# A change to a kernel

A Trainium2 kernel in raw Bass. Each change is traced through the code before it is run; then its result is given, and at the end why.

## The inputs

The reference program's inputs, by name, type and shape:

~~~text
x: float32 [100000, 128]
src: int32 [25000]
dst: int32 [25000]
edge_attr_50: float32 [25000, 50]
edge_weight: float32 [25000]
L0_gnn_W_n2m: float32 [128, 64]
L0_gnn_W_edge: float32 [50, 64]
L0_gnn_W_q: float32 [64, 64]
L0_gnn_b_q: float32 [64]
L0_gnn_W_k: float32 [64, 64]
L0_gnn_b_k: float32 [64]
L0_gnn_W_v: float32 [64, 64]
L0_gnn_b_v: float32 [64]
L0_gnn_W_e: float32 [64, 64]
L0_gnn_W_skip: float32 [64, 64]
L0_gnn_b_skip: float32 [64]
L0_gnn_W_beta: float32 [192, 1]
L0_gnn_W_m2n: float32 [64, 128]
L1_gnn_w1: float32 [128, 128]
L1_gnn_w2: float32 [128, 128]
L1_gnn_b: float32 [128]
~~~

## The kernel

This version passes the check below. Parts that the changes do not touch are left out, as marked.

~~~python
from contextlib import ExitStack
import concourse.bass as bass
from concourse import mybir
F32 = mybir.dt.float32
BF16 = mybir.dt.bfloat16
I32 = mybir.dt.int32
ALU = mybir.AluOpType
ACT = mybir.ActivationFunctionType
AX_X = mybir.AxisListType.X
P = 128
D = 128
DM = 64
R = 50
H = 4
C = DM // H
NJ = 4
GN = NJ * P
U = 4
EPS = 1e-5
TOP = 88.0
FAR = 1e38
LEAD = 60.0
NZ = 3
NP = 1
PADDED, FILLS, FILL_E, DROPS, R_O, DSTEPS, ROWS = range(1, 8)
QSCALE = 1.0 / C ** 0.5
def wait(eng, sem, value):
    if not (isinstance(value, int) and value <= 0):
        eng.wait_ge(sem, value)
def live(k, lag, n):
    return not isinstance(k, int) or 0 <= k - lag < n
def back(k, u, it, lag):
    return k - lag, (u - lag) % U, it + (u - lag) // U
def uses(n, slot):
    return -(-(n - slot) // U)
def run_steps(eng, n, lag, step):
    first, whole = max(1, -(-lag // U)), (n - 1) // U
    for k in range(first * U):
        step(k, k % U, k // U)
    with eng.Fori(first, whole) as it:
        for u in range(U):
            step(it * U + u, u, it)
    for k in range(whole * U, n + lag):
        step(k, k % U, k // U)
def all_steps(n, lag, step):
    for k in range(n + lag):
        step(k, k % U, k // U)
def gnn_kernel(nc, x, xT, src, dst, ea, eaT, ew, w_n2mT, w_edgeT, w_q, b_q, w_k, b_k, w_v, b_v,
               w_e, w_skip, b_skip, w_beta, w_m2n, w_1, w_2, b_1, out):
    N = x.shape[0]
    E = src.shape[1]
    T = -(-E // (P * U)) * U
    EP = P * T
    G = -(-N // (GN * U)) * U
    assert G == T and G * GN - N < GN and EP - E < T
    VLAST = T - (EP - E)
    T2 = T // 2
    T4 = T // NJ
    G1 = T2 // 2
    GC = G1 + 8
    E1 = 8
    UV = 12
    UZ = 10
    KQ = 2
    TC = T // 4
    SCANS = H + H * C
    h_tab = nc.dram_tensor("h_tab", (N, D), F32, kind="Internal").ap()
    h_two = nc.dram_tensor("h_two", (GC * GN, D), F32, kind="Internal").ap()
    hd_scr = nc.dram_tensor("hd_scr", (T2, P, 2 * D), F32, kind="Internal").ap()
    dst_tab = nc.dram_tensor("dst_s", (EP + 2, 1), I32, kind="Internal").ap()
    ea_s = nc.dram_tensor("ea_s", (EP, R), F32, kind="Internal").ap()
    ea_t = ea_s.rearrange("(p t) r -> p t r", p=P)
    eaT_s = nc.dram_tensor("eaT_s", (T2, R, 2 * P), F32, kind="Internal").ap()
    agg_scr = nc.dram_tensor("agg_scr", (EP, D), F32, kind="Internal").ap()
    agg_pt = agg_scr.rearrange("(p t) d -> p t d", p=P)
    src_tab = nc.dram_tensor("src_s", (E, 1), I32, kind="Internal").ap()
    ew_tab = nc.dram_tensor("ew_s", (E, 1), F32, kind="Internal").ap()
    dst_s, src_s, ew_s = (tab.rearrange("n a -> a n") for tab in (dst_tab, src_tab, ew_tab))
    with ExitStack() as ctx:
        def sb(name, shape, dt=F32):
            return ctx.enter_context(nc.sbuf_tensor(name, shape, dt))
        def sem(name):
            return ctx.enter_context(nc.semaphore(name))
        pt = ctx.enter_context(nc.psum_tensor("pt", [P, 2, 512], F32))
        pk = ctx.enter_context(nc.psum_tensor("pk", [P, 2, 512], F32))
        pd = ctx.enter_context(nc.psum_tensor("pd", [P, 2, NJ, 256], F32))
        pd_bank = pd[:, :, :, :].rearrange("p s (b j) n -> p s b (j n)", b=2)
# ... lines 88 to 91 left out
        val = sb("val", [P, H, C, T])
        alpha = sb("alpha", [P, H, T])
        scan_buf = sb("scan_buf", [P, H * (4 * T + 1)])
        def scan_part(first, n):
            return scan_buf[:, H * first:H * (first + n)].rearrange("p (h t) -> p h t", h=H)
        cexp = scan_part(0, T)
# ... lines 98 to 103 left out
        sidx = sb("sidx", [P, T], I32)
        ring_a = sb("ring_a", [P, U, D])
        ring_b = sb("ring_b", [P, U, D])
        pair = sb("pair", [P, 2, 2 * D])
        carg = pair[:, 0, 0:D]
        ea_in = sb("ea_in", [P, 1, R])
        q_sb = sb("q_sb", [P, 2, DM])
        prod = sb("prod", [P, 2, DM])
        own = sb("own", [P, 5 * D])
        o3 = own[:, 2 * D:4 * D].rearrange("p (i n) -> p i n", i=2)
        xg = sb("xg", [P, U, GN])
        hd_own = own[:, 0:2 * D]
        oT = [ring_b[:, 0, :], ring_b[:, 1, :], own[:, 4 * D:5 * D]]
        mloc = [own[:, 0:2 * (T + 1)].rearrange("p (h t) -> p h t", h=2), sb("mloc_b", [P, 2, T + 1])[:, :, :]]
        decay = own[:, 2 * (T + 1):2 * (T + 1) + H * TC].rearrange("p (h t) -> p h t", h=H)
        hd2 = [ring_a[:, 0:2, :].rearrange("p a f -> p (a f)"), ring_a[:, 2:4, :].rearrange("p a f -> p (a f)"),
               ring_b[:, 2:4, :].rearrange("p a f -> p (a f)"), hd_own]
        stats_b = sb("stats_b", [P, U, 2, 3])
        lv_b = sb("lv_b", [P, U, 2])
        rs_b = sb("rs_b", [P, U, 2])
        nb_b = sb("nb_b", [P, U, 2])
        xgT = scan_buf[:, 0:U * GN].rearrange("p (u n) -> p u n", u=U)
# ... lines 126 to 131 left out
        em = sb("em", [P, 2, NJ])
        ep = sb("ep", [P, 2, NJ])
# ... lines 134 to 138 left out
        def rs_of(ju, i):
            return rs[:, ju, i // 2, i % 2:i % 2 + 1]
        def nb_of(ju, i):
            return nb[:, ju, i // 2, i % 2:i % 2 + 1]
        def mean_of(ju, i):
            return stats[:, ju, i // 2, i % 2, 1:2]
        ident = sb("ident", [P, P])
# ... lines 146 to 149 left out
        r_o = sb("r_o", [P, 2, D + 1])
# ... lines 151 to 178 left out
        CH = EP // 8
# ... lines 180 to 208 left out
        fade = sb("fade", [P, 2 * H])
        carn = prod[:, :, :].rearrange("p a n -> p (a n)")[:, 0:DM + H]
        S = {n: sem(n) for n in (
            "w_in", "pad_in", "ea_cp", "ea_cp2", "z_cp", "edge_in", "setup", "ident", "wprod", "wcopy",
            "rows_in", "issued", "drop_in", "checked", "ordered",
            "g_all", "g_iota", "g_rank", "ranked", "g_one", "g_ea", "g_out", "g_back", "g_turn",
            "t_a", "xsT_a", "kv_a", "q_a", "v_a", "pr_a", "al_a",
            "mm_d1", "cl_d1", "em_d1", "ep_d1", "be_d1", "pre_d1", "bn_d1", "lv_d1", "rs_d1", "nb_d1", "na_d1",
            "piece_a", "log_a", "sc", "sc_pe", "sc_act",
            "os_b1", "t_b1", "oT_b1", "mm_b1", "cl_b1", "em_b1", "xb_b1", "ep_b1", "be_b1", "pre_b1", "bn_b1",
            "lv_b1", "rs_b1", "h_b1", "na_b1",
            "h_cp", "agg_b2", "run_b2", "skip_c", "agg_st", "x_in", "x_sc", "t_d2", "hT_d2", "mm_d2", "u_d2", "bn_d2", "lv_d2", "rs_d2", "out_d2", "na_d2",
            "t_c", "tc_c", "mm_c", "u_c", "bn_c", "lv_c", "rs_c", "z_c")}
        ring = {n: [sem(f"{n}{u}") for u in range(U)] for n in (
            "xsd_in", "xg_in", "xgT_in", "h_st",
            "hd_st", "h_sc", "hg_in", "z_st", "hd_in")}
        last = T // U * 16
        ring["ea_in"] = [sem(f"ea_in{i}") for i in range(2)]
        UG = 6
        hs_in = [sem(f"hs_in{i}") for i in range(UG)]
        n0 = N - GN
        def node0(g):
            return n0 if isinstance(g, int) and g == G - 1 else g * GN
        def rows_of(tab, g):
            b = node0(g)
            if isinstance(b, int):
                return tab[b:b + GN, :].rearrange("(p j) f -> p (j f)", j=NJ)
            return tab[bass.ds(b, GN), :].rearrange("(p j) f -> p (j f)", j=NJ)
        def store_group(eng, tab, st, j, ju):
            if isinstance(j, int) and j == G - 1:
                for q in range(U):
                    eng.wait_ge(ring[st][q], last - (16 if q == ju else 0))
            eng.dma_start(rows_of(tab, j), hout[ju]).then_inc(ring[st][ju], 16)
        val_row = val[:, :, :, :].rearrange("p h c t -> p (h c t)")
        hv_in = [sem(f"hv_in{i}") for i in range(UV)]
        z_sc = [sem(f"z_sc{i}") for i in range(UZ)]
        def z_rows(q):
            i = UV + q % UZ
            return val_row[:, i * GN:(i + 1) * GN]
        def h_rows(g):
            if g < G1:
                return xg[:, g % U, :]
            i = (g - G1) % UV
            return val_row[:, i * GN:(i + 1) * GN]
        def h_sem(g):
            return ring["hg_in"][g % U] if g < G1 else hv_in[(g - G1) % UV]
        def h_uses(g):
            return 16 * (g // U + 1) if g < G1 else 16 * ((g - G1) // UV + 1)
        def bank_of(g):
            return (g - G1 + 1) % 2 if g >= G1 else 0
        block = ctx.enter_context(nc.Block())
        @block.sync
        def _(sp):
            sp.wait_ge(S["setup"], PADDED)
            sp.dma_start(dst_s[0:1, 0:1], pad_i[0:1, P - 1:P]).then_inc(S["pad_in"], 16)
            sp.dma_start(dst_s[0:1, 1:E + 1], dst).then_inc(S["pad_in"], 16)
            sp.dma_start(dst_s[0:1, E + 1:EP + 2], pad_i[0:1, 0:EP + 1 - E]).then_inc(S["pad_in"], 16)
            sp.wait_ge(S["setup"], FILL_E)
            sp.dma_start(s_int[0:P - 1, :], src[0:1, 0:(P - 1) * T].rearrange("a (p t) -> (a p) t", t=T))\
                .then_inc(S["edge_in"], 16)
# ... lines 269 to 281 left out
            sp.wait_ge(S["setup"], R_O)
            sp.dma_start(r_o[DM:P, 1, :], r_o[0:DM, 0, :]).then_inc(S["rows_in"], 16)
            sp.wait_ge(S["ea_cp"], 16)
            sp.wait_ge(S["ordered"], 1)
            def step_a(k, u, it):
                j = k - 2
                if j >= 0 and j % 2 == 0:
                    if j == 2 * E1:
                        sp.wait_ge(S["ea_cp2"], 16)
                    wait(sp, S["kv_a"], j - 2)
                    sp.dma_start(pair[0:R, j // 2 % 2, :], eaT_s[j // 2, :, :]).then_inc(ring["ea_in"][j // 2 % 2], 16)
                if live(k, 0, T):
                    wait(sp, S["pre_d1"], k - U + 1)
                    sp.dma_start(xg[:, u, :], rows_of(x, k)).then_inc(ring["xg_in"][u], 16)
                    wait(sp, S["mm_d1"], k - U + 1)
                    sp.dma_start(xgT[:, u, :], xT[k, :, :]).then_inc(ring["xgT_in"][u], 16)
            all_steps(T, 2, step_a)
            for q in range(U):
                sp.wait_ge(ring["h_st"][q], last)
            def load_h(g):
                if U <= g < G1:
                    sp.wait_ge(S["u_d2"], g - U + 1)
                elif g >= G1 + UV:
                    sp.wait_ge(S["u_d2"], g - UV + 1)
                if g == G1:
                    sp.wait_ge(S["os_b1"], T2)
                if g == GC:
                    for q in range(U):
                        sp.wait_ge(ring["h_sc"][q], 32 * uses(T2, q))
                sp.dma_start(h_rows(g), rows_of(h_two if g < GC else h_tab, g)).then_inc(h_sem(g), 16)
            for g in range(GC):
                sp.dma_start(rows_of(h_two, g), rows_of(h_tab, g)).then_inc(S["h_cp"], 16)
            sp.wait_ge(S["h_cp"], 16 * GC)
            sp.wait_ge(S["mm_d1"], G)
            sp.wait_ge(S["pre_d1"], G)
# ... lines 317 to 328 left out
            for q in range(U):
                sp.wait_ge(ring["hd_st"][q], 16 * uses(T2, q))
            def store_agg(q):
                sp.wait_ge(S["run_b2"], NJ * q + NJ - 1)
                sp.dma_start(agg_pt[:, NJ * q:NJ * q + NJ, :], agg[:, NJ * q:NJ * q + NJ, :]).then_inc(S["agg_st"], 16)
# ... lines 334 to 350 left out
        def _(gp):
# ... lines 352 to 358 left out
            with gp.If(unsorted > 0):
# ... lines 360 to 404 left out
                with gp.Fori(0, T2) as q:
                    for i in range(2):
# ... lines 407 to 409 left out
                        gp.dma_start(eaT_s[bass.ds(q, 1), :, i * P:(i + 1) * P].rearrange("a r p -> p (a r)"),
                                     ea_in[:, 0, :], allow_slow_non_contiguous=True).then_inc(S["g_turn"], 16)
                        gp.wait_ge(S["g_turn"], q * 64 + (32 * i + 32))
                gp.wait_ge(S["g_back"], 7 * 16)
# ... lines 414 to 417 left out
                u = k % U
                if k >= U:
                    gp.wait_ge(S["t_a"], k - U + 1)
                gp.indirect_dma_start(out=ring_a[:, u, :], out_offset=None, in_=x[:, :],
                                      in_offset=bass.IndirectOffsetOnAxis(ap=gidx[:, k, 0:1], axis=0))\
                    .then_inc(ring["xsd_in"][u], 16)
                gp.indirect_dma_start(out=ring_b[:, u, :], out_offset=None, in_=x[:, :],
                                      in_offset=bass.IndirectOffsetOnAxis(ap=gidx[:, k, 1:2], axis=0))\
                    .then_inc(ring["xsd_in"][u], 16)
            for q in range(U):
                gp.wait_ge(ring["h_st"][q], last)
            gp.wait_ge(S["h_cp"], 16 * GC)
            for k in range(T2):
                u = k % U
                gp.wait_ge(S["h_b1"], k + 1)
                gp.wait_ge(S["na_b1"], k + 1)
                for i in range(2):
                    gp.indirect_dma_start(out=h_tab[:, :],
                                          out_offset=bass.IndirectOffsetOnAxis(ap=sidx[:, 2 * k + i:2 * k + i + 1], axis=0),
                                          in_=hd2[u][:, i * D:(i + 1) * D], in_offset=None, bounds_check=top_row,
                                          oob_is_err=False).then_inc(ring["h_sc"][u], 16)
            for q in range(U):
                gp.wait_ge(ring["h_sc"][q], 32 * uses(T2, q))
            gp.wait_ge(S["t_a"], T)
            gp.wait_ge(S["mm_b1"], T2)
            for q in range(U):
                gp.wait_ge(ring["hd_st"][q], 16 * uses(T2, q))
            for k in range(T):
                if k >= UG:
# ... lines 447 to 453 left out
            def scatter_quad(q):
                gp.wait_ge(S["z_c"], q + 1)
                for i in range(NJ):
                    k = NJ * q + i
                    gp.indirect_dma_start(out=out[:, :],
                                          out_offset=bass.IndirectOffsetOnAxis(ap=sidx[:, k:k + 1], axis=0),
                                          in_=z_rows(q)[:, i * D:(i + 1) * D], in_offset=None, bounds_check=top_row,
                                          oob_is_err=False).then_inc(z_sc[q % UZ], 16)
            for q in range(T4 - 4):
                scatter_quad(q)
            gp.wait_ge(S["agg_st"], 16 * T4)
            gp.indirect_dma_start(out=agg_x, out_offset=None, in_=agg_scr[:, :],
                                  in_offset=bass.IndirectOffsetOnAxis(ap=rows_x[:, 0:1], axis=0))\
                .then_inc(S["x_in"], 16)
            gp.indirect_dma_start(out=h_x, out_offset=None, in_=h_tab[:, :],
                                  in_offset=bass.IndirectOffsetOnAxis(ap=gidx[:, 0, 1:2], axis=0))\
                .then_inc(S["x_in"], 16)
            for q in range(T4 - 4, T4):
                scatter_quad(q)
            gp.wait_ge(S["sc"], 10)
            gp.indirect_dma_start(out=out[:, :],
                                  out_offset=bass.IndirectOffsetOnAxis(ap=rows_x[:, 1:2], axis=0),
                                  in_=z_x, in_offset=None, bounds_check=top_row, oob_is_err=False)\
                .then_inc(S["x_sc"], 16)
        @block.tensor
        def _(pe):
            pe.wait_ge(S["w_in"], 16 * 16)
            pe.matmul(pk[:, 0, 0:3 * DM], n2mT, kvq_w, start=True, stop=True).then_inc(S["wprod"], 1)
            pe.matmul(pk[0:R, 1, 0:DM], edgeT, e_w, start=True, stop=True).then_inc(S["wprod"], 1)
            pe.matmul(pt[0:DM, 0, 0:P], skip_w, n2mT, start=True, stop=True).then_inc(S["wprod"], 1)
            pe.wait_ge(S["wcopy"], 2)
            pe.matmul(pt[:, 1, 0:D + 1], wnsT, r_c[:, :], start=True, stop=True).then_inc(S["wprod"], 1)
            pe.matmul(pd[0:1, 0, 0, 0:D + 1], bskip, r_c[:, :], start=True, stop=True).then_inc(S["wprod"], 1)
            pe.wait_ge(S["wcopy"], 5)
            pe.wait_ge(S["rows_in"], 4 * 16)
            pe.wait_ge(S["ident"], 2)
            for k in range(T + 2):
                if k > 1:
# ... lines 492 to 502 left out
                if k < T:
# ... lines 504 to 509 left out
                    pe.transpose(pt[:, u % 2, 0:P], ring_b[:, u, :], ident[:, :])
                    pe.transpose(pt[:, u % 2, P:2 * P], ring_a[:, u, :], ident[:, :]).then_inc(S["t_a"], 1)
                    pe.wait_ge(ring["xgT_in"][u], 16 * (k // U + 1))
                    if k > 1:
                        pe.wait_ge(S["pre_d1"], k - 1)
                    for b in range(2):
                        pe.matmul(pd[:, u % 2, 2 * b:2 * b + 2, 0:D + 1], ones3[:, :], bias_x2,
                                  start=True, stop=False)
                        for j in (2 * b, 2 * b + 1):
                            mm = pe.matmul(pd[:, u % 2, j, 0:D + 1], xgT[:, u, j * P:(j + 1) * P], w_sx[:, 0:D + 1],
                                           start=False, stop=j % 2 == 1)
                    mm.then_inc(S["mm_d1"], 1)
            pe.wait_ge(S["sc"], 1)
            pe.transpose(pt[0:H, 0, 0:P], sum_a[:, 0:H], ident[:, :])
            pe.transpose(pt[0:H, 0, P:2 * P], sum_b[:, 0:H], ident[:, :]).then_inc(S["sc_pe"], 1)
            pe.wait_ge(S["sc"], 2)
            pe.transpose(pt[:, 1, 0:H], cumT[0:H, 0:P], ident[0:H, 0:H])
            pe.transpose(pt[:, 1, H:2 * H], cumT[0:H, 1:P + 1], ident[0:H, 0:H]).then_inc(S["sc_pe"], 1)
            pe.wait_ge(S["sc"], 4)
            pe.transpose(pt[0:DM + H, 0, 0:P], sum_a[:, 0:DM + H], ident[:, :])
            pe.transpose(pt[0:DM + H, 0, P:2 * P], sum_b[:, 0:DM + H], ident[:, :]).then_inc(S["sc_pe"], 1)
            pe.wait_ge(S["sc"], 5)
            pe.transpose(pt[:, 1, 0:DM + H], cumT[0:DM + H, 0:P], ident[0:DM + H, 0:DM + H]).then_inc(S["sc_pe"], 1)
            pe.wait_ge(S["sc"], 6)
            def b1_turn(k):
                pe.wait_ge(S["os_b1"], k + 1)
                if k > 0:
                    pe.wait_ge(S["oT_b1"], k)
                pe.transpose(pt[:, 1, 0:P], o3[:, k % 2, :], ident[:, :]).then_inc(S["t_b1"], 1)
            def b1_product(j):
                pe.wait_ge(S["oT_b1"], j + 1)
                if j > 1:
                    pe.wait_ge(S["pre_b1"], j - 1)
                for i in range(2):
                    o = pd_bank[:, j % 2, i, 0:2 * D + 1]
                    pe.matmul(o, ones3[:, :], bias3[:, 0:2 * D + 1], start=True, stop=False)
                    pe.matmul(o, xdT_all[:, 2 * j + i, :], w_sx[:, :], start=False, stop=False)
                    mm = pe.matmul(pd_bank[:, j % 2, i, 0:D + 1], oT[j % 3], r_o[:, i, :], start=False, stop=True)
                mm.then_inc(S["mm_b1"], 1)
            def d2_turn(g):
                pe.wait_ge(h_sem(g), h_uses(g))
                if g == G1:
                    pe.wait_ge(S["oT_b1"], T2)
                elif 0 < g <= G1 + 1:
                    pe.wait_ge(S["hT_d2"], g if g < G1 else g - 1)
                elif g > 0:
                    pe.wait_ge(S["hT_d2"], g - 1)
                for i in range(NJ):
                    mm = pe.transpose(pt[:, bank_of(g), i * P:(i + 1) * P], h_rows(g)[:, i * D:(i + 1) * D], ident[:, :])
                mm.then_inc(S["t_d2"], 1)
            def d2_product(g):
                pe.wait_ge(S["hT_d2"], g + 1)
                if g > 1:
                    pe.wait_ge(S["u_d2"], g - 1)
                pe.matmul(pk[:, g % 2, :].rearrange("p (j f) -> p j f", j=NJ), ones3[:, :], bias_z4,
                          start=True, stop=False)
                for i in range(NJ):
                    mm = pe.matmul(pk[:, g % 2, i * D:(i + 1) * D], xgT[:, g % 2, i * P:(i + 1) * P],
                                   w1_sb[:, :], start=False, stop=i == NJ - 1)
                mm.then_inc(S["mm_d2"], 1)
            b1_turn(0)
            b1_turn(1)
# ... lines 572 to 583 left out
            for k in range(T4 + 1):
                if k < T4:
# ... lines 586 to 592 left out
                    for i in range(NJ):
                        mm = pe.transpose(pd_bank[:, u, 1, i * P:(i + 1) * P], agg[:, NJ * k + i, :], ident[:, :])
                    mm.then_inc(S["t_c"], 1)
                if k > 0:
                    j = k - 1
# ... lines 598 to 601 left out
                        pe.wait_ge(S["u_d2"], G)
                    pe.matmul(pk[:, j % 2, :].rearrange("p (j f) -> p j f", j=NJ), ones3[:, :], bias_z4,
                              start=True, stop=False)
                    for i in range(NJ):
                        o = pk[:, j % 2, i * D:(i + 1) * D]
                        pe.matmul(o, xgT[:, j % 2, i * P:(i + 1) * P], w1_sb[:, :], start=False, stop=False)
                        mm = pe.matmul(o, xgT[:, 2 + j % 2, i * P:(i + 1) * P], w2_sb[:, :], start=False,
                                       stop=i == NJ - 1)
                    mm.then_inc(S["mm_c"], 1)
            pe.wait_ge(S["sc"], 7)
            pe.transpose(pt[:, 0, 0:P], run_a, ident[:, :])
            pe.transpose(pt[:, 0, P:2 * P], run_b, ident[:, :]).then_inc(S["sc_pe"], 1)
            pe.wait_ge(S["x_in"], 2 * 16)
            pe.transpose(pt[:, 1, 0:P], h_x, ident[:, :])
            pe.transpose(pt[:, 1, P:2 * P], agg_x, ident[:, :]).then_inc(S["sc_pe"], 1)
            pe.wait_ge(S["sc_act"], 6)
            pe.wait_ge(S["sc"], 8)
            pe.wait_ge(S["u_c"], T4)
            o = pk[:, 0, 0:D]
            pe.matmul(o, ones3[:, :], bias3[:, 2 * D + 1:3 * D + 1], start=True, stop=False)
            pe.matmul(o, hT_x, w1_sb[:, :], start=False, stop=False)
            pe.matmul(o, aggT_x, w2_sb[:, :], start=False, stop=False)
            pe.matmul(o, run_cumT[:, 0:P], w2_sb[:, :], start=False, stop=True).then_inc(S["sc_pe"], 1)
        def inv_std(act, spread, per, log_v, r, mv_sem, lv_sem, rs_sem, j):
            wait(act, mv_sem, j + 1)
            act.activation(log_v, spread, ACT.Ln, bias=eps_c[:, 0:1], scale=per).then_inc(lv_sem, 1)
            wait(act, lv_sem, j + 1)
            act.activation(r, log_v, ACT.Exp, scale=-0.5).then_inc(rs_sem, 1)
        def exp_minus(act, e, logit, sign, cl_sem, em_sem, j):
            act.activation(e, logit, ACT.Relu, bias=top_c[:, 0:1], scale=sign).then_inc(cl_sem, 1)
            wait(act, cl_sem, j + 1)
            act.activation(e, e, ACT.Exp, bias=top_c[:, 0:1], scale=-1.0).then_inc(em_sem, 1)
        eps_c = sb("eps_c", [P, 1])
        top_c = sb("top_c", [P, 1])
        @block.scalar
        def _(act):
# ... lines 638 to 663 left out
            def scale_rows(ju, n, first=0):
                for i in range(first, n):
                    ins = act.activation(hout[ju][:, i * D:(i + 1) * D], hpre[:, ju, i * D:(i + 1) * D],
                                         ACT.Identity, bias=nb_of(ju, i), scale=rs_of(ju, i))
                return ins
            act.wait_ge(S["z_cp"], 16)
            def chunk_exps(c):
                cols = slice(c * TC, (c + 1) * TC)
                act.wait_ge(S["log_a"], c + 1)
                act.activation(decay, decay, ACT.Exp)
                act.activation(alpha[:, :, cols], alpha[:, :, cols], ACT.Exp).then_inc(S["sc_act"], 1)
            def step_a(k, u, it):
# ... lines 676 to 707 left out
                if live(k, 1, T):
                    wait(act, S["lv_d1"], j + 1)
                    act.activation(rs[:, ju, :, :], lv[:, ju, :, :], ACT.Exp, scale=-0.5).then_inc(S["rs_d1"], 1)
                if live(k, 4, T):
                    g, gu, _ = back(k, u, it, 4)
                    wait(act, S["na_d1"], g + 1)
                    store_group(act, h_tab, "h_st", g, gu)
            all_steps(T, 4, step_a)
            chunk_exps(3)
            act.wait_ge(S["sc"], 3)
            act.activation(fade[:, :], fade[:, :], ACT.Exp)
            act.activation(cexp[:, :, :], cexp[:, :, :], ACT.Exp).then_inc(S["sc_act"], 1)
            def b1_evict(k):
                act.wait_ge(S["t_b1"], k + 1)
                if k > 2:
                    act.wait_ge(S["mm_b1"], k - 2)
                act.activation(oT[k % 3], pt[:, 1, 0:P], ACT.Copy).then_inc(S["oT_b1"], 1)
            def b1_gate(j):
                act.wait_ge(S["mm_b1"], j + 1)
                if j > 1:
                    act.wait_ge(S["pre_b1"], j - 1)
                exp_minus(act, em[:, j % 2, 0:2], pd_bank[:, j % 2, :, D], 1.0, S["cl_b1"], S["em_b1"], j)
                act.activation(pair[:, j % 2, :].rearrange("p (i f) -> p i f", i=2),
                               pd_bank[:, j % 2, :, D + 1:2 * D + 1], ACT.Copy).then_inc(S["xb_b1"], 1)
            def b1_rows(j):
                ju = j % U
                act.wait_ge(S["h_b1"], j + 1)
                if j >= U:
                    act.wait_ge(ring["h_sc"][ju], 32 * (j // U))
                    act.wait_ge(ring["hd_st"][ju], 16 * (j // U))
                for i in range(NP):
                    ins = act.activation(hd2[ju][:, i * D:(i + 1) * D], hpre_b[:, ju, i * D:(i + 1) * D],
                                         ACT.Identity, bias=nb_b[:, ju, i:i + 1], scale=rs_b[:, ju, i:i + 1])
                ins.then_inc(S["na_b1"], 1)
            def d2_evict(g):
                act.wait_ge(S["t_d2"], g + 1)
                if g > 1:
                    act.wait_ge(S["mm_d2"], g - 1)
                act.activation(xgT[:, g % 2, :], pt[:, bank_of(g), :], ACT.Copy).then_inc(S["hT_d2"], 1)
            def d2_rows(g):
                act.wait_ge(S["out_d2"], g + 1)
                if g >= U:
                    act.wait_ge(ring["z_st"][g % U], 16 * (g // U))
                scale_rows(g % U, NZ).then_inc(S["na_d2"], 1)
            def d2_store(g):
                act.wait_ge(S["na_d2"], g + 1)
                store_group(act, out, "z_st", g, g % U)
            def d2_spread(g):
                inv_std(act, stats[:, g % U, :, :, 2], 1.0 / D, lv[:, g % U, :, :], rs[:, g % U, :, :],
                        S["bn_d2"], S["lv_d2"], S["rs_d2"], g)
            act.wait_ge(S["sc"], 6)
            b1_evict(0)
            b1_evict(1)
            for s in range(T2 + 3):
                if s < T2:
                    b1_gate(s)
                if s + 2 < T2:
                    b1_evict(s + 2)
                if 0 <= s - 3:
                    b1_rows(s - 3)
# ... lines 768 to 780 left out
            def c_evict(k):
                u = k % 2
                act.wait_ge(S["t_c"], k + 1)
                if k > 1:
                    act.wait_ge(S["mm_c"], k - 1)
                else:
                    act.wait_ge(S["mm_d2"], G - 1 + k)
                act.activation(xgT[:, u, :], pd_bank[:, u, 0, :], ACT.Copy)
                act.activation(xgT[:, 2 + u, :], pd_bank[:, u, 1, :], ACT.Copy).then_inc(S["tc_c"], 1)
            def weigh_rows(t):
                act.wait_ge(hs_in[t % UG], 16 * (t // UG + 1))
                act.activation(agg[:, t, :], agg[:, t, :], ACT.Copy, scale=ew_t[:, t:t + 1]).then_inc(S["agg_b2"], 1)
            for g in range(G1, G + 5):
                if g < G:
# ... lines 795 to 810 left out
                    for t in range(NJ * (k + KQ), min(NJ * (k + KQ + 1), T)):
                        weigh_rows(t)
                if k > 0:
                    j = k - 1
                    inv_std(act, stats[:, j % U, :, :, 2], 1.0 / D, lv[:, j % U, :, :], rs[:, j % U, :, :],
                            S["bn_c"], S["lv_c"], S["rs_c"], j)
            act.wait_ge(S["sc_pe"], 6)
            act.activation(hT_x, pt[:, 1, 0:P], ACT.Copy)
            act.activation(aggT_x, pt[:, 1, P:2 * P], ACT.Copy).then_inc(S["sc_act"], 1)
            act.wait_ge(S["sc"], 9)
            act.activation(lv_x, stats_x[:, 0, 2:3], ACT.Ln, bias=eps_c[:, 0:1], scale=1.0 / D).then_inc(S["sc_act"], 1)
            act.wait_ge(S["sc_act"], 7)
            act.activation(rs_x, lv_x, ACT.Exp, scale=-0.5).then_inc(S["sc_act"], 1)
        @block.vector
        def _(dve):
            chain = [0]
            s_ch = sem("chain")
            def link(ins):
                chain[0] += 1
                ins.then_inc(s_ch, 1)
                dve.wait_ge(s_ch, chain[0])
# ... lines 832 to 916 left out
            def pair_stats(ju, pairs):
                for i in range(pairs):
                    two = hpre[:, ju, 2 * i * D:2 * (i + 1) * D].rearrange("p (j f) -> p f j", j=2)
                    ins = dve.bn_stats(stats[:, ju, i, :, :].rearrange("p j s -> p (j s)"), two)
                return ins
            def neg_mean(ju, pairs):
                return dve.scalar_tensor_tensor(out=nb[:, ju, 0:pairs, :], in0=stats[:, ju, 0:pairs, :, 1],
                                                scalar=-1.0, in1=rs[:, ju, 0:pairs, :], op0=ALU.mult, op1=ALU.mult)
            def normalise(to, pieces, ju, n, first=0):
                for i in range(first, n):
                    ins = dve.tensor_scalar(to(i), pieces(i), mean_of(ju, i), rs_of(ju, i),
                                            ALU.subtract, ALU.mult)
                return ins
            pieces = [0]
            def piece_done(ins):
                pieces[0] += 1
                ins.then_inc(S["piece_a"], 1)
            def last_piece():
                wait(dve, S["piece_a"], pieces[0])
            def local_max(c, h):
                m = mloc[h // 2]
                return dve.tensor_tensor_scan(m[:, h % 2, 1 + c * TC:1 + (c + 1) * TC], far[:, c * TC:(c + 1) * TC],
                                              alpha[:, h, c * TC:(c + 1) * TC],
                                              m[:, h % 2, c * TC:c * TC + 1] if c else -FAR, ALU.add, ALU.max)
            def below_max(c, two):
                a, b = c * TC, (c + 1) * TC
                al = alpha[:, 2 * two:2 * two + 2, a:b]
                dve.tensor_tensor(al, al, mloc[two][:, :, a + 1:b + 1], ALU.subtract)
                return dve.tensor_tensor(decay[:, 2 * two:2 * two + 2, :], mloc[two][:, :, a:b],
                                         mloc[two][:, :, a + 1:b + 1], ALU.subtract)
            def cut_runs(c):
                return dve.tensor_tensor(decay, decay, far[:, c * TC:(c + 1) * TC].rearrange("p (a t) -> p a t", a=1)
                                         .to_broadcast([P, H, TC]), ALU.add)
            def weigh(c, i, n):
                h, q = i // n, i % n
                w = C // n
                vh = val[:, h, q * w:(q + 1) * w, c * TC:(c + 1) * TC]
                return dve.tensor_tensor(vh, vh, alpha[:, h, c * TC:(c + 1) * TC].rearrange("p (a t) -> p a t", a=1)
                                         .to_broadcast([P, w, TC]), ALU.mult)
            def run_scan(c, i):
                a, b = c * TC, (c + 1) * TC
                h = i if i < H else (i - H) // C
                row = alpha[:, h, :] if i < H else val[:, h, (i - H) % C, :]
                return dve.tensor_tensor_scan(row[:, a:b], decay[:, h, :], row[:, a:b],
                                              row[:, a - 1:a] if c else 0.0, ALU.mult, ALU.add)
# ... lines 962 to 1030 left out
            dve.tensor_copy(sum_b[:, 0:H], pfar[:, T - 1:T].to_broadcast([P, H])).then_inc(S["sc"], 1)
# ... lines 1032 to 1055 left out
            dve.tensor_tensor(cexp[:, :, :], pfar[:, :].rearrange("p (a t) -> p a t", a=1).to_broadcast([P, H, T]),
                              cexp[:, :, :], ALU.subtract).then_inc(S["sc"], 1)
            for i in range(SCANS):
                ins = run_scan(3, i)
# ... lines 1060 to 1065 left out
            dve.tensor_copy(sum_b[:, 0:DM].rearrange("p (h c) -> p h c", h=H), keep4.to_broadcast([P, H, C]))
            dve.tensor_copy(sum_b[:, DM:DM + H], fade[:, H:2 * H]).then_inc(S["sc"], 1)
            dve.memset(cumT[0:DM + H, 0:1], 0.0)
            dve.wait_ge(S["sc_pe"], 3)
            link(dve.tensor_copy(keepT[0:DM + H, :], pt[0:DM + H, 0, P:2 * P]))
            dve.tensor_tensor_scan(cumT[0:DM + H, 1:P + 1], keepT[0:DM + H, :], pt[0:DM + H, 0, 0:P], 0.0,
                                   ALU.mult, ALU.add).then_inc(S["sc"], 1)
            for q in range(U):
                dve.wait_ge(ring["h_st"][q], last)
            dve.wait_ge(S["sc_pe"], 4)
            link(dve.tensor_copy(carn[:, :], pt[:, 1, 0:DM + H]))
            for h in range(H):
                ins = dve.scalar_tensor_tensor(out=alpha[:, h, :], in0=cexp[:, h, :], scalar=carn[:, DM + h:DM + h + 1],
                                               in1=alpha[:, h, :], op0=ALU.mult, op1=ALU.add)
            link(ins)
            dve.reciprocal(alpha[:, :, :], alpha[:, :, :])
            for h in range(H):
                for c in range(C):
                    ins = dve.scalar_tensor_tensor(out=val[:, h, c, :], in0=cexp[:, h, :],
                                                   scalar=carn[:, h * C + c:h * C + c + 1], in1=val[:, h, c, :],
                                                   op0=ALU.mult, op1=ALU.add)
            ins.then_inc(S["sc"], 1)
            dve.wait_ge(S["sc"], 6)
            dve.tensor_tensor_scan(psame[:, :], same[:, :], same[:, :], 1.0, ALU.min, ALU.min)
            def b1_gather_o(k):
                if k > 1:
                    dve.wait_ge(S["t_b1"], k - 1)
                dve.tensor_tensor(o3[:, k % 2, :].rearrange("p (i h c) -> p h c i", i=2, h=H),
                                  val[:, :, :, 2 * k:2 * k + 2],
                                  alpha[:, :, 2 * k:2 * k + 2].rearrange("p h (a i) -> p h a i", a=1)
                                  .to_broadcast([P, H, C, 2]), ALU.mult).then_inc(S["os_b1"], 1)
            def b1_mix(j):
                ju = j % U
                dve.wait_ge(S["em_b1"], j + 1)
                dve.tensor_scalar(ep[:, j % 2, 0:2], em[:, j % 2, 0:2], 1.0, None, ALU.add).then_inc(S["ep_b1"], 1)
                dve.wait_ge(S["ep_b1"], j + 1)
                dve.reciprocal(beta[:, j % 2, 0:2], ep[:, j % 2, 0:2]).then_inc(S["be_b1"], 1)
                dve.wait_ge(S["xb_b1"], j + 1)
                if j >= U:
                    dve.wait_ge(S["h_b1"], j - U + 1)
                    dve.wait_ge(S["na_b1"], j - U + 1)
                dve.wait_ge(S["be_b1"], j + 1)
                for i in range(2):
                    ins = dve.scalar_tensor_tensor(out=hpre_b[:, ju, i * D:(i + 1) * D], in0=pd_bank[:, j % 2, i, 0:D],
                                                   scalar=beta[:, j % 2, i:i + 1],
                                                   in1=pair[:, j % 2, i * D:(i + 1) * D], op0=ALU.mult, op1=ALU.add)
                ins.then_inc(S["pre_b1"], 1)
                dve.wait_ge(S["pre_b1"], j + 1)
                dve.bn_stats(stats_b[:, ju, :, :].rearrange("p j s -> p (j s)"),
                             hpre_b[:, ju, :].rearrange("p (j f) -> p f j", j=2)).then_inc(S["bn_b1"], 1)
            def b1_rows(j):
                ju = j % U
                dve.wait_ge(S["rs_b1"], j + 1)
                dve.scalar_tensor_tensor(out=nb_b[:, ju, :], in0=stats_b[:, ju, :, 1], scalar=-1.0, in1=rs_b[:, ju, :],
                                         op0=ALU.mult, op1=ALU.mult)
                if j >= U:
                    dve.wait_ge(ring["h_sc"][ju], 32 * (j // U))
                    dve.wait_ge(ring["hd_st"][ju], 16 * (j // U))
                for i in range(NP, 2):
                    ins = dve.tensor_scalar(hd2[ju][:, i * D:(i + 1) * D], hpre_b[:, ju, i * D:(i + 1) * D],
                                            stats_b[:, ju, i, 1:2], rs_b[:, ju, i:i + 1], ALU.subtract, ALU.mult)
                ins.then_inc(S["h_b1"], 1)
            def run_sum(t):
                dve.wait_ge(S["agg_b2"], t + 1)
                if t > 1:
                    dve.wait_ge(S["run_b2"], t - 1)
                if t > 0:
                    dve.scalar_tensor_tensor(out=agg[:, t, :], in0=agg[:, t - 1, :], scalar=same[:, t:t + 1],
                                             in1=agg[:, t, :], op0=ALU.mult, op1=ALU.add).then_inc(S["run_b2"], 1)
            def d2_relu(j):
                ju = j % U
                if j >= U:
                    dve.wait_ge(S["out_d2"], j - U + 1)
                    dve.wait_ge(S["na_d2"], j - U + 1)
                dve.wait_ge(S["mm_d2"], j + 1)
                dve.wait_ge(h_sem(j), h_uses(j))
                dve.scalar_tensor_tensor(out=hpre[:, ju, :], in0=pk[:, j % 2, :], scalar=0.0, in1=h_rows(j),
                                         op0=ALU.max, op1=ALU.add).then_inc(S["u_d2"], 1)
            def d2_rows(g):
                gu = g % U
                dve.wait_ge(S["rs_d2"], g + 1)
                neg_mean(gu, NJ // 2)
                if g >= U:
                    dve.wait_ge(ring["z_st"][gu], 16 * (g // U))
                normalise(lambda i: hout[gu][:, i * D:(i + 1) * D],
                          lambda i: hpre[:, gu, i * D:(i + 1) * D], gu, NJ, NZ).then_inc(S["out_d2"], 1)
            def d2_stats(j):
                dve.wait_ge(S["u_d2"], j + 1)
                pair_stats(j % U, NJ // 2).then_inc(S["bn_d2"], 1)
            for s in range(3):
                b1_gather_o(s)
            for s in range(T2 + 2):
                if s + 3 < T2:
                    b1_gather_o(s + 3)
                if 0 <= s - 1 < T2:
                    b1_mix(s - 1)
                if 0 <= s - 2:
                    b1_rows(s - 2)
                g = s // 2
                if s < T2 and s % 2 == 0 and g >= 2:
                    d2_stats(g - 2)
                elif s < T2 and s % 2 == 1:
                    if g >= 1:
# ... lines 1169 to 1172 left out
            def skip_heads():
                for q in range(U):
                    dve.wait_ge(ring["h_sc"][q], 32 * uses(T2, q))
                dve.wait_ge(S["ident"], 3)
                dve.reduce_sum(at_x[:, 0:1], psame[:, :], AX_X)
                dve.tensor_copy(ind[:, T - 1:T], psame[:, T - 1:T])
# ... lines 1179 to 1202 left out
            for k in range(T4 + 1):
                if k < T4:
# ... lines 1205 to 1211 left out
                    dve.scalar_tensor_tensor(out=hpre[:, ku, :], in0=pk[:, k % 2, :], scalar=0.0, in1=xg[:, ku, :],
                                             op0=ALU.max, op1=ALU.add).then_inc(S["u_c"], 1)
                    for t in range(NJ * (k + KQ), min(NJ * (k + KQ + 1), T)):
                        run_sum(t)
# ... lines 1216 to 1224 left out
                if k == T4 - KQ:
                    dve.wait_ge(S["run_b2"], T - 1)
                    dve.tensor_copy(run_a, agg[:, T - 1, :])
                    dve.tensor_copy(run_b, psame[:, T - 1:T].to_broadcast([P, D])).then_inc(S["sc"], 1)
            dve.wait_ge(S["sc_pe"], 5)
            dve.memset(run_cumT[:, 0:1], 0.0)
            link(dve.tensor_copy(run_keepT, pt[:, 0, P:2 * P]))
            dve.tensor_tensor_scan(run_cumT[:, 1:P + 1], run_keepT, pt[:, 0, 0:P], 0.0, ALU.mult, ALU.add)\
                .then_inc(S["sc"], 1)
            dve.wait_ge(S["sc_pe"], 7)
            link(dve.scalar_tensor_tensor(out=u_x, in0=pk[:, 0, 0:D], scalar=0.0, in1=h_x, op0=ALU.max, op1=ALU.add))
            dve.bn_stats(stats_x[:, :, :].rearrange("p j s -> p (j s)"),
                         u_x.rearrange("p (f j) -> p f j", j=1).to_broadcast([P, D, 2])).then_inc(S["sc"], 1)
            dve.wait_ge(S["sc"], 9)
            dve.wait_ge(S["sc_act"], 8)
            dve.tensor_scalar(z_x, u_x, stats_x[:, 0, 1:2], rs_x[:, 0:1], ALU.subtract, ALU.mult).then_inc(S["sc"], 1)
_OUT = ((100000, 128), "float32")
def kernel(**inputs):
    import numpy as _np
    import concourse.bacc as _bacc
    from concourse import mybir as _mybir
    from concourse.bass_utils import run_bass_kernel_spmd as _run
    a = {k: _np.ascontiguousarray(v) for k, v in inputs.items()}
# ... lines 1248 to 1268 left out
    args = {k: nc.dram_tensor(f"in_{k}", v.shape, _mybir.dt.from_np(v.dtype), kind="ExternalInput").ap()
            for k, v in arrays.items()}
    out = nc.dram_tensor("out_z", _OUT[0], _mybir.dt.from_np(_np.dtype(_OUT[1])), kind="ExternalOutput").ap()
# ... lines 1272 to 1275 left out
~~~

## The check

Each version is built for the chip and then run in the instruction-level simulator with its race detector on. The run must end, and the outputs must be finite and agree with the reference within bounds. A version can fail by a data race, a semaphore race, a deadlock, NaN or inf, wrong values, a read of memory that it has not written, or a refusal by the build. The simulator fills memory that was never written with NaN and refuses most reads of bytes that still belong to an earlier tile.

## Change 1, to the kernel above

~~~diff
--- before.py
+++ after.py
@@ -18,6 +18,7 @@
 U = 4
 EPS = 1e-5
 TOP = 88.0
+CAP = 1e38
 FAR = 1e38
 LEAD = 60.0
 NZ = 3
@@ -60,6 +61,7 @@
     GC = G1 + 8
     E1 = 8
     UV = 12
+    HD = 2
     UZ = 10
     KQ = 2
     TC = T // 4
@@ -110,10 +112,12 @@
         q_sb = sb("q_sb", [P, 2, DM])
         prod = sb("prod", [P, 2, DM])
         own = sb("own", [P, 5 * D])
-        o3 = own[:, 2 * D:4 * D].rearrange("p (i n) -> p i n", i=2)
         xg = sb("xg", [P, U, GN])
         hd_own = own[:, 0:2 * D]
-        oT = [ring_b[:, 0, :], ring_b[:, 1, :], own[:, 4 * D:5 * D]]
+        o_two = [ring_b[:, 0:2, :].rearrange("p a f -> p (a f)"), own[:, 2 * D:4 * D]]
+        o_rows = val[:, :, :, :].rearrange("p h c t -> p (h c) t")
+        def oT(k):
+            return o_two[k // 2 % 2][k % 2 * DM:(k % 2 + 1) * DM, :]
         mloc = [own[:, 0:2 * (T + 1)].rearrange("p (h t) -> p h t", h=2), sb("mloc_b", [P, 2, T + 1])[:, :, :]]
         decay = own[:, 2 * (T + 1):2 * (T + 1) + H * TC].rearrange("p (h t) -> p h t", h=H)
         hd2 = [ring_a[:, 0:2, :].rearrange("p a f -> p (a f)"), ring_a[:, 2:4, :].rearrange("p a f -> p (a f)"),
@@ -215,7 +219,7 @@
             "t_a", "xsT_a", "kv_a", "q_a", "v_a", "pr_a", "al_a",
             "mm_d1", "cl_d1", "em_d1", "ep_d1", "be_d1", "pre_d1", "bn_d1", "lv_d1", "rs_d1", "nb_d1", "na_d1",
             "piece_a", "log_a", "sc", "sc_pe", "sc_act",
-            "os_b1", "t_b1", "oT_b1", "mm_b1", "cl_b1", "em_b1", "xb_b1", "ep_b1", "be_b1", "pre_b1", "bn_b1",
+            "scaled", "t_b1", "oT_b1", "mm_b1", "em_b1", "xb_b1", "ep_b1", "be_b1", "pre_b1", "bn_b1",
             "lv_b1", "rs_b1", "h_b1", "na_b1",
             "h_cp", "agg_b2", "run_b2", "skip_c", "agg_st", "x_in", "x_sc", "t_d2", "hT_d2", "mm_d2", "u_d2", "bn_d2", "lv_d2", "rs_d2", "out_d2", "na_d2",
             "t_c", "tc_c", "mm_c", "u_c", "bn_c", "lv_c", "rs_c", "z_c")}
@@ -256,6 +260,9 @@
             return 16 * (g // U + 1) if g < G1 else 16 * ((g - G1) // UV + 1)
         def bank_of(g):
             return (g - G1 + 1) % 2 if g >= G1 else 0
+        def over_sum(eng, h):
+            return eng.tensor_tensor(val[:, h, :, :], val[:, h, :, :],
+                                     alpha[:, h, :].rearrange("p (a t) -> p a t", a=1).to_broadcast([P, C, T]), ALU.mult)
         block = ctx.enter_context(nc.Block())
         @block.sync
         def _(sp):
@@ -304,7 +311,7 @@
                 elif g >= G1 + UV:
                     sp.wait_ge(S["u_d2"], g - UV + 1)
                 if g == G1:
-                    sp.wait_ge(S["os_b1"], T2)
+                    sp.wait_ge(S["t_b1"], T2)
                 if g == GC:
                     for q in range(U):
                         sp.wait_ge(ring["h_sc"][q], 32 * uses(T2, q))
@@ -424,6 +431,9 @@
                 gp.indirect_dma_start(out=ring_b[:, u, :], out_offset=None, in_=x[:, :],
                                       in_offset=bass.IndirectOffsetOnAxis(ap=gidx[:, k, 1:2], axis=0))\
                     .then_inc(ring["xsd_in"][u], 16)
+            gp.wait_ge(S["sc"], 6)
+            for h in range(HD, H):
+                over_sum(gp, h).then_inc(S["scaled"], 1)
             for q in range(U):
                 gp.wait_ge(ring["h_st"][q], last)
             gp.wait_ge(S["h_cp"], 16 * GC)
@@ -470,7 +480,7 @@
                 .then_inc(S["x_in"], 16)
             for q in range(T4 - 4, T4):
                 scatter_quad(q)
-            gp.wait_ge(S["sc"], 10)
+            gp.wait_ge(S["sc"], 11)
             gp.indirect_dma_start(out=out[:, :],
                                   out_offset=bass.IndirectOffsetOnAxis(ap=rows_x[:, 1:2], axis=0),
                                   in_=z_x, in_offset=None, bounds_check=top_row, oob_is_err=False)\
@@ -530,12 +540,13 @@
             pe.transpose(pt[0:DM + H, 0, P:2 * P], sum_b[:, 0:DM + H], ident[:, :]).then_inc(S["sc_pe"], 1)
             pe.wait_ge(S["sc"], 5)
             pe.transpose(pt[:, 1, 0:DM + H], cumT[0:DM + H, 0:P], ident[0:DM + H, 0:DM + H]).then_inc(S["sc_pe"], 1)
-            pe.wait_ge(S["sc"], 6)
+            pe.wait_ge(S["sc"], 7)
             def b1_turn(k):
-                pe.wait_ge(S["os_b1"], k + 1)
                 if k > 0:
                     pe.wait_ge(S["oT_b1"], k)
-                pe.transpose(pt[:, 1, 0:P], o3[:, k % 2, :], ident[:, :]).then_inc(S["t_b1"], 1)
+                for i in range(2):
+                    mm = pe.transpose(pt[0:DM, 1, i * P:(i + 1) * P], o_rows[:, :, 2 * k + i], ident[:, :])
+                mm.then_inc(S["t_b1"], 1)
             def b1_product(j):
                 pe.wait_ge(S["oT_b1"], j + 1)
                 if j > 1:
@@ -544,7 +555,7 @@
                     o = pd_bank[:, j % 2, i, 0:2 * D + 1]
                     pe.matmul(o, ones3[:, :], bias3[:, 0:2 * D + 1], start=True, stop=False)
                     pe.matmul(o, xdT_all[:, 2 * j + i, :], w_sx[:, :], start=False, stop=False)
-                    mm = pe.matmul(pd_bank[:, j % 2, i, 0:D + 1], oT[j % 3], r_o[:, i, :], start=False, stop=True)
+                    mm = pe.matmul(pd_bank[:, j % 2, i, 0:D + 1], oT(j)[:, i * P:(i + 1) * P], r_o[j % 2 * DM:(j % 2 + 1) * DM, j % 2, :], start=False, stop=True)
                 mm.then_inc(S["mm_b1"], 1)
             def d2_turn(g):
                 pe.wait_ge(h_sem(g), h_uses(g))
@@ -608,14 +619,14 @@
                         mm = pe.matmul(o, xgT[:, 2 + j % 2, i * P:(i + 1) * P], w2_sb[:, :], start=False,
                                        stop=i == NJ - 1)
                     mm.then_inc(S["mm_c"], 1)
-            pe.wait_ge(S["sc"], 7)
+            pe.wait_ge(S["sc"], 8)
             pe.transpose(pt[:, 0, 0:P], run_a, ident[:, :])
             pe.transpose(pt[:, 0, P:2 * P], run_b, ident[:, :]).then_inc(S["sc_pe"], 1)
             pe.wait_ge(S["x_in"], 2 * 16)
             pe.transpose(pt[:, 1, 0:P], h_x, ident[:, :])
             pe.transpose(pt[:, 1, P:2 * P], agg_x, ident[:, :]).then_inc(S["sc_pe"], 1)
             pe.wait_ge(S["sc_act"], 6)
-            pe.wait_ge(S["sc"], 8)
+            pe.wait_ge(S["sc"], 9)
             pe.wait_ge(S["u_c"], T4)
             o = pk[:, 0, 0:D]
             pe.matmul(o, ones3[:, :], bias3[:, 2 * D + 1:3 * D + 1], start=True, stop=False)
@@ -719,14 +730,14 @@
             act.activation(cexp[:, :, :], cexp[:, :, :], ACT.Exp).then_inc(S["sc_act"], 1)
             def b1_evict(k):
                 act.wait_ge(S["t_b1"], k + 1)
-                if k > 2:
-                    act.wait_ge(S["mm_b1"], k - 2)
-                act.activation(oT[k % 3], pt[:, 1, 0:P], ACT.Copy).then_inc(S["oT_b1"], 1)
+                if k > 3:
+                    act.wait_ge(S["mm_b1"], k - 3)
+                act.activation(oT(k), pt[0:DM, 1, 0:2 * P], ACT.Copy).then_inc(S["oT_b1"], 1)
             def b1_gate(j):
                 act.wait_ge(S["mm_b1"], j + 1)
                 if j > 1:
                     act.wait_ge(S["pre_b1"], j - 1)
-                exp_minus(act, em[:, j % 2, 0:2], pd_bank[:, j % 2, :, D], 1.0, S["cl_b1"], S["em_b1"], j)
+                act.activation(em[:, j % 2, 0:2], pd_bank[:, j % 2, :, D], ACT.Exp, scale=-1.0).then_inc(S["em_b1"], 1)
                 act.activation(pair[:, j % 2, :].rearrange("p (i f) -> p i f", i=2),
                                pd_bank[:, j % 2, :, D + 1:2 * D + 1], ACT.Copy).then_inc(S["xb_b1"], 1)
             def b1_rows(j):
@@ -755,7 +766,7 @@
             def d2_spread(g):
                 inv_std(act, stats[:, g % U, :, :, 2], 1.0 / D, lv[:, g % U, :, :], rs[:, g % U, :, :],
                         S["bn_d2"], S["lv_d2"], S["rs_d2"], g)
-            act.wait_ge(S["sc"], 6)
+            act.wait_ge(S["sc"], 7)
             b1_evict(0)
             b1_evict(1)
             for s in range(T2 + 3):
@@ -817,7 +828,7 @@
             act.wait_ge(S["sc_pe"], 6)
             act.activation(hT_x, pt[:, 1, 0:P], ACT.Copy)
             act.activation(aggT_x, pt[:, 1, P:2 * P], ACT.Copy).then_inc(S["sc_act"], 1)
-            act.wait_ge(S["sc"], 9)
+            act.wait_ge(S["sc"], 10)
             act.activation(lv_x, stats_x[:, 0, 2:3], ACT.Ln, bias=eps_c[:, 0:1], scale=1.0 / D).then_inc(S["sc_act"], 1)
             act.wait_ge(S["sc_act"], 7)
             act.activation(rs_x, lv_x, ACT.Exp, scale=-0.5).then_inc(S["sc_act"], 1)
@@ -1078,26 +1089,25 @@
                 ins = dve.scalar_tensor_tensor(out=alpha[:, h, :], in0=cexp[:, h, :], scalar=carn[:, DM + h:DM + h + 1],
                                                in1=alpha[:, h, :], op0=ALU.mult, op1=ALU.add)
             link(ins)
-            dve.reciprocal(alpha[:, :, :], alpha[:, :, :])
+            dve.reciprocal(alpha[:, :, :], alpha[:, :, :]).then_inc(S["sc"], 1)
+            dve.wait_ge(S["sc"], 6)
+            link(dve.tensor_tensor(cexp[:, :, :], cexp[:, :, :], alpha[:, :, :], ALU.mult))
             for h in range(H):
+                if h < HD:
+                    link(over_sum(dve, h))
+                else:
+                    dve.wait_ge(S["scaled"], h - HD + 1)
                 for c in range(C):
                     ins = dve.scalar_tensor_tensor(out=val[:, h, c, :], in0=cexp[:, h, :],
                                                    scalar=carn[:, h * C + c:h * C + c + 1], in1=val[:, h, c, :],
                                                    op0=ALU.mult, op1=ALU.add)
             ins.then_inc(S["sc"], 1)
-            dve.wait_ge(S["sc"], 6)
+            dve.wait_ge(S["sc"], 7)
             dve.tensor_tensor_scan(psame[:, :], same[:, :], same[:, :], 1.0, ALU.min, ALU.min)
-            def b1_gather_o(k):
-                if k > 1:
-                    dve.wait_ge(S["t_b1"], k - 1)
-                dve.tensor_tensor(o3[:, k % 2, :].rearrange("p (i h c) -> p h c i", i=2, h=H),
-                                  val[:, :, :, 2 * k:2 * k + 2],
-                                  alpha[:, :, 2 * k:2 * k + 2].rearrange("p h (a i) -> p h a i", a=1)
-                                  .to_broadcast([P, H, C, 2]), ALU.mult).then_inc(S["os_b1"], 1)
             def b1_mix(j):
                 ju = j % U
                 dve.wait_ge(S["em_b1"], j + 1)
-                dve.tensor_scalar(ep[:, j % 2, 0:2], em[:, j % 2, 0:2], 1.0, None, ALU.add).then_inc(S["ep_b1"], 1)
+                dve.tensor_scalar(ep[:, j % 2, 0:2], em[:, j % 2, 0:2], CAP, 1.0, ALU.min, ALU.add).then_inc(S["ep_b1"], 1)
                 dve.wait_ge(S["ep_b1"], j + 1)
                 dve.reciprocal(beta[:, j % 2, 0:2], ep[:, j % 2, 0:2]).then_inc(S["be_b1"], 1)
                 dve.wait_ge(S["xb_b1"], j + 1)
@@ -1152,11 +1162,7 @@
             def d2_stats(j):
                 dve.wait_ge(S["u_d2"], j + 1)
                 pair_stats(j % U, NJ // 2).then_inc(S["bn_d2"], 1)
-            for s in range(3):
-                b1_gather_o(s)
             for s in range(T2 + 2):
-                if s + 3 < T2:
-                    b1_gather_o(s + 3)
                 if 0 <= s - 1 < T2:
                     b1_mix(s - 1)
                 if 0 <= s - 2:
@@ -1235,7 +1241,7 @@
             link(dve.scalar_tensor_tensor(out=u_x, in0=pk[:, 0, 0:D], scalar=0.0, in1=h_x, op0=ALU.max, op1=ALU.add))
             dve.bn_stats(stats_x[:, :, :].rearrange("p j s -> p (j s)"),
                          u_x.rearrange("p (f j) -> p f j", j=1).to_broadcast([P, D, 2])).then_inc(S["sc"], 1)
-            dve.wait_ge(S["sc"], 9)
+            dve.wait_ge(S["sc"], 10)
             dve.wait_ge(S["sc_act"], 8)
             dve.tensor_scalar(z_x, u_x, stats_x[:, 0, 1:2], rs_x[:, 0:1], ALU.subtract, ALU.mult).then_inc(S["sc"], 1)
 _OUT = ((100000, 128), "float32")
~~~

### Trace

1. Hunks in order.
   - `CAP = 1e38` and `HD = 2` are new.
   - `o3` and the list `oT` go. `o_two` (`ring_b[:, 0:2, :]` and `own[:, 2D:4D]`), the view `o_rows` of `val`, and a function `oT(k)` giving a 64-partition half come.
   - Semaphores `os_b1` and `cl_b1` go; `scaled` comes.
   - `over_sum` multiplies one head of `val` by `alpha`.
   - The sync queue's `load_h(G1)` waits on `t_b1` instead of `os_b1`.
   - GpSimd waits for `sc` 6 and scales heads 2 and 3. Its final wait becomes 11.
   - TensorE waits for `sc` 7, and `b1_turn` does two transposes into `pt[0:64, 1, 0:256]`. The product contracts over 64 rows, and later waits rise to 8 and 9.
   - ScalarE: the evict guard becomes `k - 3`, the gate is one Exp, and waits rise to 7 and 10.
   - VectorE: the reciprocal increments `sc`, `cexp` is scaled, heads 0 and 1 are scaled, and the gather is removed. `ep` uses `CAP`, and the last wait is 10.

2. Sizes. With N = 100000, G = T = 49·4 = 196, so T2 = 98, T4 = 49, G1 = 49. `val` holds 64·196 = 12544 words per partition. No SBUF tensor is added, since every new name is a view.

3. `sc` count. Only VectorE is seen to increment it. After the `cumT` scan for 64+4 rows the value is 5. The reciprocal gives 6, the last `scalar_tensor_tensor` 7, `run_b` 8, the `run_cumT` scan 9, `bn_stats` 10, `z_x` 11. TensorE waits 7, 8, 9; ScalarE 7 and 10; VectorE 6, 7, 10; GpSimd 6 and 11. Each printed wait names the increment it needs. Any wait in left-out lines cannot be checked.

4. Are GpSimd's operands ready at `sc` 6? It reads `alpha`, which the reciprocal writes and whose completion carries the increment. `val` was written by the earlier scans on VectorE, and the Trainium skill's PSUM page calls the VectorE queue strict FIFO. After those scans the engine also waits for `sc_pe` 4 and on `chain`, through `link(...)`. The GpSimd operands are SBUF only, so the no-PSUM rule is met. Each of its cores reads its own partitions, and heads 2 and 3 are independent of each other, so the warning about cores running ahead does not bite.

5. Does VectorE collide with it? Before its waits on `scaled`, VectorE writes `cexp` and `val[:, 0]`, `val[:, 1]`; GpSimd writes `val[:, 2]`, `val[:, 3]`; `alpha` is only read. For h = 2 the line `dve.wait_ge(S["scaled"], h - HD + 1)` waits for 1, for h = 3 for 2. The two increments come from one queue in order. On VectorE, `link` follows the `cexp` product and each `over_sum`, so the following reads see finished writes. Settled by those waits.

6. Could GpSimd's wait hang? It sits after all 196 pairs of gathers. `sc` 6 needs `h_st` from ScalarE's stores and `sc_pe` 4 from TensorE, and no printed line of that path needs GpSimd work placed later. The next GpSimd lines already waited for `h_st` and later for `h_b1`. No cycle.

7. Arithmetic. Before: (val + cexp·carn)·alpha. Now val·alpha + (cexp·alpha)·carn, the same up to rounding. `carn[:, h*C + c]` holds the numerator carries, columns 64..67 the sums, and the sum line still uses the unscaled `cexp`, since scaling comes afterwards.

8. Transposes. `o_rows[:, :, 2 * k + i]` is [128, 64] with step 196 words; the output `pt[0:DM, 1, i*128:(i+1)*128]` is [64, 128]. Row order is (h c), as in the old `(i h c)` within one i. Both fit 256 of the bank's 512 columns. All of `val` was written before `sc` 7. Trip 0 needs bank 1 free: the `carn` copy out of it precedes `sc` 7. Trip 1 waits `oT_b1` 1, trip 97 waits 97, so each turn starts after the preceding evict.

9. The `oT` ring. k = 0: buffer 0, rows 0–63; k = 1: buffer 0, rows 64–127; k = 2, 3: buffer 1; k = 4 returns to k = 0's place. `wait_ge(S["mm_b1"], k - 3)` at k = 4 asks for 1, so product 0 has read it. At k = 97 it asks for 94, product 93, the same place. k = 3 needs no guard. The ScalarE copy moves input partitions 0–63 to output 64–127 for odd k, and both start partitions are quadrant starts.

10. What else lies under those bytes? `own[:, 256:512]` overlaps `mloc[0]` (0:394) and `decay` (394:590). Their printed users are the scan stages, finished before `sc` 7, for which ScalarE waits. `hd_own` is 0:256 and `hd2[2]` is `ring_b[:, 2:4]`, both disjoint. Aliases in left-out lines cannot be seen.

11. Product. For j = 0, `r_o[0:64, 0, :]` meets `oT` rows 0–63; for j = 1, `r_o[64:128, 1, :]` meets rows 64–127. The sync queue's `sp.dma_start(r_o[DM:P, 1, :], r_o[0:DM, 0, :])` fills the second copy, and TensorE waits for `rows_in`. Lhs is [64, 128], rhs [64, 129], output [128, 129]. Could two row tiles write one bank at once? Inside a group the `xdT_all` matmul precedes the 64-row one. If it spans all 128 rows (x has 128 features) the row groups overlap. The next matmul, `ones3`, goes to bank i = 1, a different bank.

12. Gate. em = exp(-logit) with no clamp could become inf only for logits below about -88; `CAP` with `ALU.min` then gives 1e38, and the reciprocal about 1e-38. With ordinary logits em stays finite. Reuse of `em[:, j%2]` is guarded by `pre_b1` j-1, which follows the `ep` read of j-2. The removed `cl_b1` served only the two-step form; the single Exp reads PSUM after `mm_b1`.

13. Reuse of `val` by loads: `load_h(49)` waits `t_b1` 98, so every transpose has read `val`. Does this close a cycle? The last turn needs evict 96, which needs rows stored around j = 87; the old gather of k = 97, behind `b1_rows(91)`, needed about the same. The placement in the sync queue's left-out lines is unseen. `xgT` overlaps `cexp`, but its printed writer in this phase, `d2_evict`, follows ScalarE's `sc` 7.

14. Weighing: no fault follows from the printed lines. The riskiest new access is TensorE reading `val` directly while heads come from two engines; `pe.wait_ge(S["sc"], 7)` behind `scaled` closes it. Remaining risks are the sync queue's order and an overflowing Exp. The forecast is a pass.

Verdict before the run: it passes the check (chance of passing: 80 in 100).

### Result

The version produced NaN or inf.

~~~text
NonfiniteError: dt.float32@pd_set+1152:[[2048, 128], [512, 2]]_acted has 1 nonfinite elements, 0.390625%
~~~

## Trying a fix

Steps 12 and 14 named this overflowing Exp. The operand pd_set+1152 is s·1024 + D, hence pd_bank[:, 1, :, D] in an odd b1_gate; one of 256 results is nonfinite. CAP acts after the refused Exp. The repair must bound its argument first; exp_minus with cl_b1 does so on one engine.

~~~diff
--- before.py
+++ after.py
@@ -220,5 +220,5 @@
             "mm_d1", "cl_d1", "em_d1", "ep_d1", "be_d1", "pre_d1", "bn_d1", "lv_d1", "rs_d1", "nb_d1", "na_d1",
             "piece_a", "log_a", "sc", "sc_pe", "sc_act",
-            "scaled", "t_b1", "oT_b1", "mm_b1", "em_b1", "xb_b1", "ep_b1", "be_b1", "pre_b1", "bn_b1",
+            "scaled", "t_b1", "oT_b1", "mm_b1", "cl_b1", "em_b1", "xb_b1", "ep_b1", "be_b1", "pre_b1", "bn_b1",
             "lv_b1", "rs_b1", "h_b1", "na_b1",
             "h_cp", "agg_b2", "run_b2", "skip_c", "agg_st", "x_in", "x_sc", "t_d2", "hT_d2", "mm_d2", "u_d2", "bn_d2", "lv_d2", "rs_d2", "out_d2", "na_d2",
@@ -738,5 +738,5 @@
                 if j > 1:
                     act.wait_ge(S["pre_b1"], j - 1)
-                act.activation(em[:, j % 2, 0:2], pd_bank[:, j % 2, :, D], ACT.Exp, scale=-1.0).then_inc(S["em_b1"], 1)
+                exp_minus(act, em[:, j % 2, 0:2], pd_bank[:, j % 2, :, D], 1.0, S["cl_b1"], S["em_b1"], j)
                 act.activation(pair[:, j % 2, :].rearrange("p (i f) -> p i f", i=2),
                                pd_bank[:, j % 2, :, D + 1:2 * D + 1], ACT.Copy).then_inc(S["xb_b1"], 1)
~~~

The Relu keeps the Exp argument at or below 88, so its result stays near 1.7e38, finite in fp32, and CAP remains harmless. The wait on cl_b1 orders the two passes, and em_b1 still rises once per trip. One semaphore returns, no more than the passing kernel had. The run stopped inside b1, so a fault in the new transposes, the 64-row products or the reuse of val may still be hidden; the traced waits make that less likely. Chance of passing: 82 in 100.

The patched version passed the check.

The run confirms that a bounded Exp argument satisfies the check, and that the rest of the change passes with it; the patched version was not run on a chip. The patch cures the fault for the check. It gives up the single-Exp gate, bringing back the Relu pass and its `cl_b1` wait. `CAP` stays, though `em` is now finite without it. The 1.7e38 given before the run is only the upper bound of the Exp's result; for ordinary logits it is far smaller. For a logit below -88 both forms give `ALU.min` a value above 1e38, so by the code `beta` is the same: the patch removes the inf on the way that the check refuses and leaves the final value as it was.

## Why change 1 failed

The check lists NaN or inf as a failure, and here that covers an activation's result on the way, not the outputs alone. Float32 overflows for logits below about -88.72; before the change, Relu(88 + logit) followed by exp(88 - that) kept the exponent at most 88. By the code, a chip would take inf through the min to 1e38 and a `beta` near 1e-38, practically zero.

On a chip. Only the checker objects to this; by the code and the pages no harm to the result on a chip follows (not run).

The trace in hindsight. Step 12 reached the place and dismissed it. It wrote "With ordinary logits em stays finite", with no bound on the logits from any printed line. It followed `CAP` on to the reciprocal but did not apply the stated check to `em` itself, one instruction before `ALU.min`.

The printed code gave the warning twice: `exp_minus` existed to clamp at `TOP = 88.0`, and a `CAP` on `em` has a purpose only if `em` can be huge or infinite. Step 14 listed "an overflowing Exp" as a remaining risk and still forecast a pass.

Step 4 cited strict FIFO, which alone does not show finished writes, but it also named the waits on `sc_pe` 4 and `chain` after the scans, so its conclusion stands.

To carry over. When a clamp before an Exp is replaced by a cap after it, bound the Exp's own output, by a clamp on its argument or by a shown bound on its input: under a check that refuses inf on the way, a later `ALU.min` comes too late, even where the final value would be right.
